# A change to a kernel

A Trainium2 kernel in raw Bass. Each change is traced through the code before it is run; then its result is given, and at the end why.

## The inputs

From the reference program:

~~~python
kernel_name = 'mk_flamingo_gated_d1_seqx_r2_793fd1'
~~~

The reference program's inputs, by name, type and shape:

~~~text
x: float32 [4, 1024, 1024]
ctx_1024: float32 [4, 1024, 512]
g_xattn: float32 [1]
g_ffn: float32 [1]
L0_xattn_in_proj_w: float32 [1024, 512]
L0_xattn_conv_w: float32 [1024, 4]
L0_xattn_conv_b: float32 [1024]
L0_xattn_x_proj_w: float32 [64, 1024]
L0_xattn_dt_proj_w: float32 [1024, 32]
L0_xattn_dt_proj_b: float32 [1024]
L0_xattn_A_log: float32 [1024, 16]
L0_xattn_D: float32 [1024]
L0_ffn_gate_w: float32 [32, 1024]
L0_ffn_gate_bias: float32 [32]
L0_ffn_w1: float32 [32, 1024, 512]
L0_ffn_w2: float32 [32, 512, 1024]
L0_ffn_w3: float32 [32, 1024, 512]
L0_ffn_shared_gate: float32 [1024, 1024]
L0_ffn_shared_up: float32 [1024, 1024]
L0_ffn_shared_down: float32 [1024, 1024]
~~~

## The kernel

This version passes the check below. Parts that the changes do not touch are left out, as marked.

~~~python
from contextlib import ExitStack
import concourse.bass as bass
from concourse import mybir
P = 128
B, L, DM = 4, 1024, 512
DI, NST, DR, DC = 1024, 16, 32, 4
H, F, FS = 1024, 512, 1024
NE, TOPK, NG, TG = 32, 4, 4, 2
CAP = 2 * (2 * 512 * TOPK // NE)
NT = B * L
SCALE, EPS = 2.0, 1e-5
ET = DI // P
KD = DM // P
KH = H // P
TT = NT // P
ST = NE * CAP // P
TPE = CAP // P
HB = 512
# ... lines 19 to 54 left out
class Steps:
    def __init__(self, eng, sem, per):
        self.eng, self.sem, self.per, self.n, self.turn = eng, sem, per, 0, 0
# ... lines 58 to 63 left out
    def then(self, ins, gate=None):
# ... lines 65 to 67 left out
        if gate is not None:
            self.eng.sem_inc(gate, 1)
# ... lines 70 to 77 left out
def mamba_inputs(nc, io, dr):
    with ExitStack() as ctx:
        sb = lambda name, shape, dt=F32: ctx.enter_context(nc.sbuf_tensor(name, shape, dt))
        sem = Semaphores(nc, ctx)
# ... lines 82 to 166 left out
        def _(sp):
            sp.dma_start(w_in[:], io["w_in"].rearrange("(k p) e -> p k e", p=P)).then_inc(s_w2, 16)
            def load_ctx(b):
                after(sp, s_psx, (b - 1) * ET)
                sp.dma_start(ctxT[:, bass.ds((b % 2) * KD * L, KD * L)].rearrange("p (k l) -> p k l", k=KD),
                             io["ctxT"][b].rearrange("(k p) l -> p k l", p=P)).then_inc(s_ctx, 16)
            load_ctx(0)
            for dst, src in ((w_x[:], io["w_x"].rearrange("(t p) k -> p t k", p=P)), (w_dt[:], io["w_dt"]),
                             (conv_w[:], io["conv_w"].rearrange("(t p) k -> p t k", p=P)),
                             (conv_b[:], io["conv_b"]), (dt_b[:], io["dt_b"]),
                             (a_neg[:], io["a_log_d"].rearrange("(t p) k -> p t k", p=P))):
                sp.dma_start(dst, src).then_inc(s_w, 16)
            def load_x(b, et, q):
                after(sp, s_szst[et % 2], (b * (ET // 2) + et // 2) * 16)
                sp.dma_start(xz[:, et % 2, :], io["x"][b, et * P:(et + 1) * P, :]).then_inc(s_xz[et % 2], 16)
# ... lines 182 to 253 left out
        def _(act):
# ... lines 255 to 257 left out
            def low_rank(b):
                act.wait_ge(s_xp, b * ET + ET)
                after(act, s_xdst, b * 32)
                act.activation(xd[:, :], psD[:, :], ACT.Copy).then_inc(s_xd, 1)
# ... lines 262 to 266 left out
            def z_silu(b, et, q):
                act.wait_ge(s_z, q + 1)
                act.activation(xz[:, et % 2, :], xz[:, et % 2, :], ACT.Silu, bias=rstd[:, et % 2, 1:2],
                               scale=rstd[:, et % 2, 0:1]).then_inc(s_sz, 1)
            def pad(b, et, q):
                act.wait_ge(s_psx, q + 1)
                after(act, s_conv, q - 1)
                act.activation(xpad[:, et % 2, DC - 1:DC - 1 + L], psX[et % 2][:, :], ACT.Copy).then_inc(s_pad, 1)
            def softplus(b, et, q):
                act.wait_ge(s_dt, q + 1)
                after(act, s_st[et % SR], (b * (ET // SR) + et // SR) * 32)
                act.activation(rbuf[:, et % SR, :], psT[:, :], ACT.Relu, bias=dt_b[:, et:et + 1])
                act.activation(ebuf[:, et % SR, :], psT[:, :], ACT.Abs, bias=dt_b[:, et:et + 1]).then_inc(s_abs, 1)
                if et % 2:
# ... lines 281 to 285 left out
                    for e in (et - 1, et):
                        act.activation(lbuf[:, e % SR, :], ebuf[:, e % SR, :], ACT.Ln, bias=1.0).then_inc(s_ln, 1)
# ... lines 288 to 296 left out
        def _(dve):
# ... lines 298 to 323 left out
            def correction(b, et, q):
# ... lines 325 to 328 left out
                cs.then(dve.tensor_scalar(c, ebuf[:, et % SR, :], 1.0, 1.0, ALU.add, ALU.subtract))
                dve.tensor_tensor(c, ebuf[:, et % SR, :], c, ALU.subtract).then_inc(s_cor, 1)
# ... lines 331 to 351 left out
def selective_scan(nc, io, dr):
    with ExitStack() as ctx:
        sb = lambda name, shape, dt=F32: ctx.enter_context(nc.sbuf_tensor(name, shape, dt))
        sem = Semaphores(nc, ctx)
        NU = B * ET
        HR, IR = 4, 4
        HALF = ET // 2
        GATED, SPREAD, COPIED, SKIPPED = 1, (3, 6), 10, 10
        ident = sb("ident2", [P, P])
        skip = sb("skip", [P, P])
        gate = sb("gate2", [P, 1])
# ... lines 363 to 370 left out
        dbu = sb("dbu", [P, IR, L])
# ... lines 372 to 377 left out
        s_c = sem("p2_constants")
# ... lines 379 to 396 left out
        def _(sp):
# ... lines 398 to 401 left out
            def load_bc(b, n):
                sp.dma_start(bc[:, n], dr["bc"][b, n].partition_broadcast(P)).then_inc(s_bc[n], 16)
# ... lines 404 to 406 left out
            sp.dma_start(ident[:], io["ident"]).then_inc(s_c, 16)
            sp.dma_start(gate[:], io["g_x"].partition_broadcast(P)).then_inc(s_c, 16)
# ... lines 409 to 413 left out
            def batch(b):
                for et in range(ET):
# ... lines 416 to 421 left out
                    for n in range(NST):
# ... lines 423 to 425 left out
                        if n == SPREAD[1]:
                            after(sp, s_tr, 2 * i)
                            sp.dma_start(xl[:], io["x"][b].rearrange("(t p) (e c) -> e p t c", p=P, c=P)[et])\
# ... lines 429 to 441 left out
        def _(act):
            act.wait_ge(s_c, 32)
            act.activation(gate[:], gate[:], ACT.Tanh).then_inc(s_gate, 1)
            def copy_out(i):
                act.wait_ge(s_tr, 2 * i + 2)
                after(act, s_xst, i * 16)
                act.activation(xo[:], pst[:], ACT.Copy).then_inc(s_x1, 1)
            def pair(j):
                for par in range(2):
# ... lines 451 to 453 left out
                    for n in range(NST):
                        after(act, s_scan, i * NST + n - 1)
                        act.activation(da[n % 2][:, :], dl[:, par, :], ACT.Exp, scale=ad[:, par, n:n + 1]).then_inc(s_da, 1)
                        if n == 2:
                            if not first:
                                act.wait_ge(s_ys, (i - 1) * NST + SKIPPED + 2)
                            act.activation(skip[:], ident[:], ACT.Copy, scale=ad[:, par, NST:NST + 1]).then_inc(s_skip, 1)
# ... lines 461 to 465 left out
        def _(pool):
            def pair(j):
                for par in range(2):
                    i = j * 2 + par
                    pool.wait_ge(s_ld[par], j * 48 + 48)
                    for n in range(NST):
                        pool.wait_ge(s_bc[n], (j // (ET // 2)) * 16 + 16)
                        after(pool, s_scan, i * NST + n - IR + 1)
                        pool.tensor_tensor(dbu[:, n % IR, :], du[:, par, :], bc[:, n, 0, :], ALU.mult).then_inc(s_dbu, 1)
            turns(pool, NU // 2, pair)
        @block.vector
        def _(dve):
# ... lines 478 to 481 left out
            def gate_unit(i):
# ... lines 483 to 485 left out
                dve.scalar_tensor_tensor(out=yt[:, :], in0=psy[:, :], scalar=gate[:, 0:1], in1=sz[:],
                                         op0=ALU.mult, op1=ALU.mult).then_inc(s_gated, 1)
            def pair(j):
                for par in range(2):
                    i = j * 2 + par
                    first = isinstance(j, int) and i == 0
                    for n in range(NST):
# ... lines 493 to 495 left out
                        dve.tensor_tensor_scan(h[:, n % HR, :], da[n % 2][:, :], dbu[:, n % IR, :], 0.0, ALU.mult,
# ... lines 497 to 508 left out
        def _(pe):
            pe.wait_ge(s_c, 32)
            def spread(i, half):
                if half == 0:
# ... lines 513 to 515 left out
                for t in range(half * HALF, (half + 1) * HALF):
                    pe.matmul(pst[:, t, :], yt[:, t * P:(t + 1) * P], ident[:], start=True, stop=False)
                    mm = pe.matmul(pst[:, t, :], ident[:], xl[:, t, :], start=False, stop=True)
                mm.then_inc(s_tr, 1)
            def pair(j):
                for par in range(2):
                    i = j * 2 + par
                    first = isinstance(j, int) and i == 0
                    for n in range(NST):
# ... lines 525 to 527 left out
                        for hb in range(2):
                            mm = pe.matmul(psy[:, hb * HB:(hb + 1) * HB], ident[:], hc[:, n % 2, hb * HB:(hb + 1) * HB],
# ... lines 530 to 534 left out
                            pe.wait_ge(s_skip, i + 1)
                            pe.wait_ge(s_ut, i * 16 + 16)
                            for hb in range(2):
                                pe.matmul(psy[:, hb * HB:(hb + 1) * HB], skip[:], ut[:, hb * HB:(hb + 1) * HB],
                                          start=False, stop=False)
            turns(pe, NU // 2, pair)
            spread(NU - 1, 0)
            spread(NU - 1, 1)
def shared_pass(nc, io, dr, part, slots, weights, out=None):
    route = part == 0
    with ExitStack() as ctx:
        nm = lambda name: f"{name}_s{part}"
        sb = lambda name, shape, dt=F32: ctx.enter_context(nc.sbuf_tensor(nm(name), shape, dt))
        ps = lambda name, shape: ctx.enter_context(nc.psum_tensor(nm(name), shape, F32))
        named = Semaphores(nc, ctx)
        sem = lambda name: named(nm(name))
        EG = NE // NG
        KF = HB // P
        WN = KH * HB
        raw = sb("raw", [P, 2, WN])
        wsp = sb("wsp", [P, 3, 2, WN], F32R)
        ident = sb("ident", [P, P])
        gate = sb("gate", [P, 1])
        xt = sb("xt", [P, 2, H])
        xn = sb("xn", [P, 2, H]) if route else xt
        xT = sb("xT", [P, 2, 2, KH, P], F32R)
        sg = sb("sg", [P, HB])
        hT = sb("hT", [P, 2, KF, P], F32R)
        ac = sb("ac", [P, 2, H])
        psG, psU = ps("psG", [P, HB]), ps("psU", [P, HB])
        psO, psX, psH = ps("psO", [P, H]), ps("psXT", [P, 2, 4, P]), ps("psH", [P, KF, P])
        if route:
            psR = ps("psR", [P, HB])
            tri = sb("tri", [P, P])
            ones = sb("ones", [P, P])
            iota = sb("iota", [P, NE])
            lower = sb("lower", [P, NG, NG])
            bias = sb("bias", [P, NE])
            gw = sb("gw", [P, KH, NE])
            xTf = sb("xTf", [P, 2, KH, P])
            gate2 = sb("gate_scaled", [P, 1])
            tok = sb("tok", [P, 2], I32)
            step = sb("token_step", [P, 1], I32)
            zero = sb("zero_table", [P, NE * CAP // P], I32)
            stats, mv, root, rstd = sb("stats", [P, 12]), sb("mv", [P, 2]), sb("root", [P, 2]), sb("rstd", [P, 1])
            th, scores, sc = sb("th", [P, NE]), sb("scores", [P, NE]), sb("sc", [P, NG, EG])
            gm, gs = sb("gm", [P, NG, 8]), sb("gs", [P, NG])
            gt, eq, rank = sb("gt", [P, NG, NG]), sb("eq", [P, NG, NG]), sb("rank", [P, NG])
            m8, i8, idx = sb("m8", [P, 8]), sb("i8", [P, 8], U32), sb("idx", [P, TOPK])
            oh, ow = sb("oh", [P, TOPK, NE]), sb("ow", [P, TOPK, NE])
            mask, run = sb("mask", [P, NE]), sb("run", [P, NE])
            w4, ws = sb("w4", [P, TOPK]), sb("ws", [P, 2])
            pos, over, sf = sb("pos", [P, TOPK]), sb("over", [P, TOPK]), sb("sf", [P, TOPK])
            si = sb("si", [P, 2, TOPK], I32)
        else:
            x1t = sb("x1t", [P, 2, H])
# ... lines 591 to 596 stand in the diff
        s_whi, s_wlo = sem("matrix_heads"), sem("matrix_rests")
        s_tanh = sem("gate_tanh")
        s_x = [sem(f"x_loaded{i}") for i in range(2)]
        s_acl = [sem(f"acc_loaded{i}") for i in range(2)]
        s_xnst = [sem(f"xn_stored{i}") for i in range(2)]
        s_acst = [sem(f"acc_stored{i}") for i in range(2)]
        s_xn, s_xtr, s_xhi, s_xlo = sem("xn"), sem("x_transposed"), sem("x_heads"), sem("x_rests")
        s_g, s_u, s_sg, s_h = sem("gate_product"), sem("up_product"), sem("silu"), sem("hidden")
        s_htr, s_hhi, s_hlo = sem("hidden_transposed"), sem("hidden_heads"), sem("hidden_rests")
        s_d = sem("down_product")
        if route:
            s_ac = sem("acc")
        if route:
            s_init, s_tab = sem("initialised"), sem("table_zero")
            s_sct = [sem(f"tokens_scattered{i}") for i in range(2)]
            s_tok, s_ch, s_ln, s_fence = sem("token_ids"), sem("dve_steps"), sem("norm_steps"), sem("dve_gate")
            s_lg, s_th, s_mask, s_pos, s_posr = sem("logits"), sem("logits_tanh"), sem("mask"), sem("positions"), sem("pos_read")
            s_run = sem("queue_lengths")
            s_slot, s_carry = sem("slots"), sem("pool_carry")
        else:
            s_zero, s_si, s_carry = sem("rows_zero"), sem("gather_slots"), sem("pool_carry")
            s_y = [sem(f"rows_gathered{i}") for i in range(2)]
            s_half, s_sum = sem("half_added"), sem("sum_steps")
        block = ctx.enter_context(nc.Block())
        x1 = dr["x1"].rearrange("b (t p) h -> (b t) p h", p=P)
        if out is not None:
            o = out.rearrange("b (t p) h -> (b t) p h", p=P)
        xnd = dr["xn"].rearrange("(t p) h -> t p h", p=P)
        def split(j, par):
            t = j * 2 + par
            i = isinstance(t, int)
# ... lines 628 to 641 stand in the diff
                sp.wait_ge(*((s_ac, t + 1) if route else (s_sum, t * SUMS + SUMS)))
                sp.dma_start(dr["acc"][t] if route else o[t], ac[:, par, :]).then_inc(s_acst[par], 16)
# ... lines 644 to 653 stand in the diff
            def pair(j):
                for par in range(2):
                    t, first, early, last = split(j, par)
                    if not last:
                        after(sp, s_xn if route else s_xtr, t)
                        load(t + 1, 1 - par)
                    if route:
                        sp.wait_ge(s_xn, t + 1)
                        sp.dma_start(xnd[t], xn[:, par, :]).then_inc(s_xnst[par], 16)
                    if not early:
                        store(t - 2, par)
                    if not route:
                        after(sp, s_acst[par], j * 16)
                        sp.dma_start(ac[:, par, :], dr["acc"][t]).then_inc(s_acl[par], 16)
                        sp.dma_start(x1t[:, par, :], x1[t]).then_inc(s_acl[par], 16)
            turns(sp, TT // 2, pair, last=True)
            store(TT - 2, 0)
            store(TT - 1, 1)
            for s in (*(s_xnst if route else ()), *s_acst):
                sp.wait_ge(s, 16 * TT // 2)
        if route:
            @block.gpsimd
            def _(pool):
                pool.memset(ones[:], 1.0)
                pool.memset(run[:], 0.0)
                pool.memset(step[:], 2 * P)
                pool.memset(zero[:], 0).then_inc(s_init, 1)
                pool.wait_ge(s_tab, 16)
                pool.wait_ge(s_c, 16 * NC)
                def pair(j):
                    for par in range(2):
                        t, first, early, last = split(j, par)
                        if not (isinstance(j, int) and j == 0):
                            pool.wait_ge(s_sct[par], j * 16 * TOPK)
                            pool.tensor_tensor(tok[:, par:par + 1], tok[:, par:par + 1], step[:], ALU.add).then_inc(s_tok, 1)
                            pool.wait_ge(s_tok, t - 1)
                        pool.wait_ge(s_slot, t + 1)
                        pool.sem_inc(s_carry, 1)
                        for k in range(TOPK):
                            pool.indirect_dma_start(dr["tab"], bass.IndirectOffsetOnAxis(ap=si[:, par, k:k + 1], axis=0),
                                                    tok[:, par:par + 1], None, bounds_check=NE * CAP - 1,
                                                    oob_is_err=False).then_inc(s_sct[par], 16)
                turns(pool, TT // 2, pair)
                for s in s_sct:
                    pool.wait_ge(s, 16 * TOPK * TT // 2)
# ... lines 699 to 704 stand in the diff
                        t = j * 2 + par
                        after(pool, s_sum, (t - 2) * SUMS + TOPK if not isinstance(t, int) or t >= 2 else 0)
                        pool.tensor_copy(si[:, par, :], slots[:, bass.ds(t * TOPK, TOPK)]).then_inc(s_si, 1)
                        pool.wait_ge(s_si, t + 1)
                        pool.sem_inc(s_carry, 1)
                        for k in range(TOPK):
                            pool.indirect_dma_start(y[:, par, k, :], None, dr["ob"],
                                                    bass.IndirectOffsetOnAxis(ap=si[:, par, k:k + 1], axis=0),
                                                    bounds_check=NE * CAP - 1, oob_is_err=False).then_inc(s_y[par], 16)
                turns(pool, TT // 2, pair)
        @block.tensor
        def _(pe):
            pe.wait_ge(s_c, 16 * NC)
            if route:
                pe.wait_ge(s_init, 1)
            def x_transpose(t, par, j):
                if route:
                    pe.wait_ge(s_xn, t + 1)
                else:
                    pe.wait_ge(s_x[par], j * 16 + 16)
                after(pe, s_xlo, 2 * t)
                for k in range(KH):
                    mm = pe.transpose(psX[:, k // 4, k % 4, :], xn[:, par, k * P:(k + 1) * P], ident[:])
                mm.then_inc(s_xtr, 1)
            def product(dst, lhs, rhs, done):
                for n, (l, r) in enumerate(zip(lhs, rhs)):
                    pe.matmul(dst, l[0], r[0], start=(n == 0), stop=False)
                    pe.matmul(dst, l[0], r[1], start=False, stop=False)
                    mm = pe.matmul(dst, l[1], r[0], start=False, stop=(n == len(lhs) - 1))
                if done is not None:
                    mm.then_inc(done, 1)
            def up(dst, m, par, done):
                product(dst[:], [[xT[:, par, c, k, :] for c in range(2)] for k in range(KH)],
                        [[wsp[:, m, c, k * HB:(k + 1) * HB] for c in range(2)] for k in range(KH)], done)
            def down(t):
                pe.wait_ge(s_hlo, t + 1)
                after(pe, s_ac if route else s_half, t)
                for hb in range(H // HB):
                    product(psO[:, hb * HB:(hb + 1) * HB], [[hT[:, c, k, :] for c in range(2)] for k in range(KF)],
                            [[wsp[:, 2, c, k * H + hb * HB:k * H + (hb + 1) * HB] for c in range(2)] for k in range(KF)],
                            s_d if hb else None)
            def pair(j):
                for par in range(2):
# ... lines 748 to 754 stand in the diff
                        after(pe, s_posr, t)
                        for k in range(KH):
# ... lines 757 to 763 stand in the diff
                    up(psU, 1, par, s_u)
# ... lines 765 to 771 stand in the diff
                        pe.wait_ge(s_mask, t + 1)
                        if not first:
                            pe.wait_ge(s_run, t)
                        pe.matmul(psR[:, NE:2 * NE], tri[:], mask[:], start=True, stop=False)
                        pe.matmul(psR[:, NE:2 * NE], ones[:], run[:], start=False, stop=True).then_inc(s_pos, 1)
            def h_transpose(t):
                pe.wait_ge(s_h, t + 1)
                after(pe, s_hlo, t)
                for k in range(KF):
                    mm = pe.transpose(psH[:, k, :], sg[:, k * P:(k + 1) * P], ident[:])
                mm.then_inc(s_htr, 1)
            x_transpose(0, 0, 0)
            turns(pe, TT // 2, pair, last=True)
            h_transpose(TT - 1)
# ... lines 786 to 791 stand in the diff
                act.wait_ge(s_xtr, t + 1)
                after(act, s_u, t - 1)
                for hb in range(2):
                    ks = slice(4 * hb, 4 * hb + 4)
                    act.activation(xT[:, par, 0, ks, :], psX[:, hb], ACT.Copy).then_inc(s_xhi, 1)
                    if route:
                        act.activation(xTf[:, par, ks, :], psX[:, hb], ACT.Copy).then_inc(s_xhi, 1)
            def pair(j):
                for par in range(2):
                    t, first, early, last = split(j, par)
                    if route and not early:
                        scaled_out(t - 2, j - 1, par)
                    if route:
                        act.wait_ge(s_lg, t + 1)
                        if not first:
                            act.wait_ge(s_ch, (t - 1) * ROUTE + 1)
                        act.activation(th[:], psR[:, 0:NE], ACT.Tanh, scale=0.5).then_inc(s_th, 1)
                    if not first:
                        h_head(t - 1)
                    act.wait_ge(s_g, t + 1)
                    after(act, s_htr, t)
                    act.activation(sg[:], psG[:], ACT.Silu).then_inc(s_sg, 1)
                    if not last:
                        x_head(t + 1, 1 - par)
            def h_head(t):
                act.wait_ge(s_htr, t + 1)
                after(act, s_d, t)
                act.activation(hT[:, 0], psH[:], ACT.Copy).then_inc(s_hhi, 1)
            def scaled_out(t, j, par):
                act.wait_ge(s_d, t + 1)
                after(act, s_acst[par], j * 16)
# ... lines 823 to 830 stand in the diff
                scaled_out(TT - 2, TT // 2 - 1, 0)
            h_head(TT - 1)
            if route:
                scaled_out(TT - 1, TT // 2 - 1, 1)
        @block.vector
        def _(dve):
            f32 = lambda ap: ap.bitcast(F32)
            XH = 4 if route else 2
            def x_rest(t, par):
                for hb in range(2):
                    ks = slice(4 * hb, 4 * hb + 4)
                    dve.wait_ge(s_xhi, XH * t + XH // 2 * (hb + 1))
                    dve.tensor_tensor(xT[:, par, 1, ks, :], psX[:, hb], f32(xT[:, par, 0, ks, :]), ALU.subtract)\
                        .then_inc(s_xlo, 1)
            def h_rest(t):
                dve.wait_ge(s_hhi, t + 1)
                dve.tensor_tensor(hT[:, 1], psH[:], f32(hT[:, 0]), ALU.subtract).then_inc(s_hlo, 1)
            def multiply(t):
                dve.wait_ge(s_sg, t + 1)
                dve.wait_ge(s_u, t + 1)
                dve.tensor_tensor(sg[:], sg[:], psU[:], ALU.mult).then_inc(s_h, 1)
            def finish(t, j, par):
                dve.wait_ge(s_d, t + 1)
                dve.wait_ge(s_acl[par], j * 32 + 32)
                dve.scalar_tensor_tensor(out=x1t[:, par, :], in0=psO[:], scalar=gate[:, 0:1], in1=x1t[:, par, :],
                                         op0=ALU.mult, op1=ALU.add).then_inc(s_half, 1)
                dve.wait_ge(s_y[par], j * 16 * TOPK + 16 * TOPK)
                for k in range(TOPK):
                    if k:
                        dve.wait_ge(s_sum, t * SUMS + k)
                    dve.scalar_tensor_tensor(out=ac[:, par, :], in0=y[:, par, k, :], scalar=weights[:, bass.ds(t * TOPK + k, 1)],
                                             in1=ac[:, par, :], op0=ALU.mult, op1=ALU.add).then_inc(s_sum, 1)
                dve.wait_ge(s_half, t + 1)
                dve.wait_ge(s_sum, t * SUMS + TOPK)
                dve.tensor_tensor(ac[:, par, :], ac[:, par, :], x1t[:, par, :], ALU.add).then_inc(s_sum, 1)
            dve.wait_ge(s_c, 16 * NC)
            dve.wait_ge(s_tanh, 1)
            if route:
                st = Steps(dve, s_ch, ROUTE)
                ln = Steps(dve, s_ln, ROOT + 2)
            def norm(t, j, par):
                ln.start(t)
                after(dve, s_xn, t)
                dve.wait_ge(s_x[par], j * 16 + 16)
                dve.bn_stats(stats[:, 0:6], xt[:, par, 0:HB])
                ln.then(dve.bn_stats(stats[:, 6:12], xt[:, par, HB:H]), s_fence)
                ln.then(dve.bn_aggr(mv[:], stats[:]))
                inverse_root(ln, dve, rstd[:], mv[:, 1:2], root)
                after(dve, s_xtr, t - 1)
                after(dve, s_xnst[par], j * 16)
                dve.tensor_scalar(xn[:, par, :], xt[:, par, :], mv[:, 0:1], rstd[:], ALU.subtract,
                                  ALU.mult).then_inc(s_xn, 1)
                ln.end()
            def choose(t):
                st.start(t)
                dve.wait_ge(s_th, t + 1)
                scf = sc[:].rearrange("p g e -> p (g e)")
                st.then(dve.tensor_scalar(scores[:], th[:], 0.5, 0.5, ALU.mult, ALU.add))
                st.then(dve.tensor_tensor(scf, scores[:], bias[:], ALU.add), s_fence)
# ... lines 890 to 897 left out
                st.then(dve.tensor_tensor(eq[:], eq[:], lower[:], ALU.mult))
                st.then(dve.tensor_tensor(gt[:], gt[:], eq[:], ALU.add))
                st.then(dve.tensor_reduce(rank[:], gt[:], AX, ALU.add))
                st.then(dve.tensor_scalar(rank[:], rank[:], float(TG), None, ALU.is_lt))
                st.then(dve.tensor_tensor(sc[:], sc[:], rank[:].unsqueeze(2).to_broadcast([P, NG, EG]), ALU.mult), s_fence)
                st.then(dve.max(m8[:], scf), s_fence)
                st.then(dve.max_index(i8[:], m8[:], scf))
                st.then(dve.tensor_copy(idx[:], i8[:, 0:TOPK]))
                st.then(dve.tensor_tensor(oh[:], iota[:].unsqueeze(1).to_broadcast([P, TOPK, NE]),
                                          idx[:].unsqueeze(2).to_broadcast([P, TOPK, NE]), ALU.is_equal))
                after(dve, s_pos, t)
                dve.tensor_reduce(mask[:], oh[:].rearrange("p k e -> p e k"), AX, ALU.add).then_inc(s_mask, 1)
                st.then(dve.tensor_tensor(ow[:], oh[:], scores[:].unsqueeze(1).to_broadcast([P, TOPK, NE]), ALU.mult))
                st.then(dve.tensor_reduce(w4[:], ow[:], AX, ALU.add))
                st.then(dve.tensor_reduce(ws[:, 0:1], w4[:], AX, ALU.add))
                st.then(dve.tensor_scalar(ws[:, 0:1], ws[:, 0:1], 1e-20, None, ALU.add))
                st.then(dve.reciprocal(ws[:, 1:2], ws[:, 0:1]))
                st.then(dve.tensor_scalar(w4[:], w4[:], ws[:, 1:2], gate2[:, 0:1], ALU.mult, ALU.mult))
                assert st.n == CHOICE
            def queue(t, j, par):
                st.resume(t, CHOICE)
                dve.wait_ge(s_pos, t + 1)
                dve.tensor_tensor(ow[:], oh[:], psR[:, NE:2 * NE].unsqueeze(1).to_broadcast([P, TOPK, NE]),
                                  ALU.mult).then_inc(s_posr, 1)
                dve.wait_ge(s_mask, t + 1)
                dve.wait_ge(s_posr, t + 1)
                dve.tensor_tensor(run[:], run[:], mask[:], ALU.add).then_inc(s_run, 1)
                dve.wait_ge(s_run, t + 1)
                st.then(dve.tensor_reduce(pos[:], ow[:], AX, ALU.add))
                st.then(dve.tensor_scalar(over[:], pos[:], float(CAP), float(DROPPED), ALU.is_ge, ALU.mult))
                st.then(dve.scalar_tensor_tensor(out=sf[:], in0=idx[:], scalar=float(CAP), in1=pos[:], op0=ALU.mult,
                                                 op1=ALU.add))
                st.then(dve.tensor_tensor(sf[:], sf[:], over[:], ALU.add))
                after(dve, s_sct[par], j * 16 * TOPK)
                dve.tensor_copy(si[:, par, :], sf[:]).then_inc(s_slot, 1)
                dve.scalar_tensor_tensor(out=weights[:, bass.ds(t * TOPK, TOPK)], in0=pos[:], scalar=float(CAP), in1=w4[:],
                                         op0=ALU.is_lt, op1=ALU.mult)
                st.then(dve.tensor_copy(slots[:, bass.ds(t * TOPK, TOPK)], sf[:]))
                st.end()
            def pair(j):
                for par in range(2):
                    t, first, early, last = split(j, par)
                    if route and not last:
                        norm(t + 1, j + par, 1 - par)
                    if route and not first:
                        queue(t - 1, j - (par == 0), 1 - par)
                    if not route and not early:
                        finish(t - 2, j - 1, par)
                    if not first:
                        h_rest(t - 1)
                    if route:
                        choose(t)
                    if not last:
                        x_rest(t + 1, 1 - par)
                    multiply(t)
            if route:
                dve.wait_ge(s_init, 1)
                dve.tensor_scalar(gate2[:], gate[:], SCALE, None, ALU.mult)
# ... lines 956 to 966 stand in the diff
            else:
                finish(TT - 2, TT // 2 - 1, 0)
            h_rest(TT - 1)
            if not route:
                finish(TT - 1, TT // 2 - 1, 1)
def experts(nc, io, dr):
    with ExitStack() as ctx:
        sb = lambda name, shape, dt=F32: ctx.enter_context(nc.sbuf_tensor(name, shape, dt))
        ps = lambda name, shape: ctx.enter_context(nc.psum_tensor(name, shape, F32))
        sem = Semaphores(nc, ctx)
        KF = F // P
        WN = KH * F
        IR, WR, XT = 4, 4, 4
        raw = sb("raw", [P, 2, WN])
        wsp = sb("wsp", [P, WR, 2, WN], F32R)
        ident = sb("ident4", [P, P])
        ids = sb("ids", [P, IR], I32)
        xg = sb("xg", [P, TPE, H])
        xT = sb("xgT", [P, TPE, 2, KH, P], F32R)
        sg = sb("sg4", [P, TPE, F])
        hT = sb("hT4", [P, TPE, 2, KF, P], F32R)
        ob = sb("ob", [P, TPE, H])
        psG = [ps(f"psG4{t}", [P, F]) for t in range(TPE)]
        psU = [ps(f"psU4{t}", [P, F]) for t in range(TPE)]
        psO = [ps(f"psO4{t}", [P, HB]) for t in range(2)]
        psT = [ps(f"psT4{t}", [P, 4, P]) for t in range(2)]
        s_c = sem("p4_constants")
        s_raw = [sem(f"p4_matrix_loaded{i}") for i in range(2)]
        s_ids = [sem(f"p4_ids_loaded{i}") for i in range(IR)]
        s_gat = [sem(f"p4_rows_gathered{i}") for i in range(TPE)]
        s_obst = [sem(f"p4_rows_stored{i}") for i in range(TPE)]
        s_whi = sem("p4_matrix_heads")
        s_wlo = sem("p4_matrix_rests")
        s_tr = sem("p4_transposed")
        s_thi = sem("p4_transposed_heads")
        s_tlo = sem("p4_transposed_rests")
        s_g = sem("p4_gate_product")
        s_u = sem("p4_up_product")
        s_sg = sem("p4_silu")
        s_h = sem("p4_hidden")
        s_d = sem("p4_down_product")
        s_oa = sem("p4_out_first_half")
        s_ob = sem("p4_out_second_half")
        s_carry = sem("p4_pool_carry")
        block = ctx.enter_context(nc.Block())
        f32 = lambda ap: ap.bitcast(F32)
        ROUNDS = [("h", 0, 0), ("x", 0, 0), ("x", 0, 1), ("h", 1, 0), ("x", 1, 0), ("x", 1, 1)]
        NR = len(ROUNDS)
        HEAD = 2 * TPE
        def rounds(e):
            last = isinstance(e, int) and e == NE - 1
            kept = [r for r in ROUNDS if r[0] == "h" or not last]
            return [(kind, t, hb, HEAD + e * NR + n, n % 2) for n, (kind, t, hb) in enumerate(kept)]
        def four(body):
            def turn(j):
                for x in range(XT):
                    body(j * XT + x, j, x)
            return turn
        @block.sync
        def _(sp):
            tab = dr["tab"].rearrange("(s p) o -> s p o", p=P)
            def load_ids(s, r):
                sp.dma_start(ids[:, r:r + 1], tab[s]).then_inc(s_ids[r], 16)
            def load_matrix(e, j, x, m):
                c = (3 * x + m) % 2
                after(sp, s_wlo, 3 * e + m - 1)
# ... lines 1033 to 1042 stand in the diff
                load_matrix(e, j, x, 2)
                if not last:
                    nj, nx = (j, x + 1) if x + 1 < XT else (j + 1, 0)
                    load_matrix(e + 1, nj, nx, 0)
                for t in range(TPE):
                    if not first:
                        sp.wait_ge(s_oa, TPE * (e - 1) + t + 1)
                        sp.wait_ge(s_ob, TPE * (e - 1) + t + 1)
                        sp.dma_start(dr["ob"].rearrange("(s p) h -> s p h", p=P)[TPE * (e - 1) + t], ob[:, t, :])\
                            .then_inc(s_obst[t], 16)
                if not (isinstance(e, int) and e + 2 >= NE):
                    for t in range(TPE):
                        sp.wait_ge(s_gat[t], e * 16 + 16)
                        load_ids(TPE * (e + 2) + t, (TPE * x + t) % IR)
                if not last:
                    load_matrix(e + 1, nj, nx, 1)
            turns(sp, NE // XT, four(expert), last=True)
            for t in range(TPE):
                sp.wait_ge(s_oa, TPE * (NE - 1) + t + 1)
                sp.wait_ge(s_ob, TPE * (NE - 1) + t + 1)
                sp.dma_start(dr["ob"].rearrange("(s p) h -> s p h", p=P)[TPE * (NE - 1) + t], ob[:, t, :])\
                    .then_inc(s_obst[t], 16)
            for s in s_obst:
                sp.wait_ge(s, 16 * NE)
        @block.gpsimd
        def _(pool):
            def expert(e, j, x):
                for t in range(TPE):
                    pool.wait_ge(s_ids[(TPE * x + t) % IR], (e // 2) * 16 + 16)
                    if isinstance(e, int) and e < 2:
                        pool.wait_ge(s_tr, 2 * t + 2) if e else None
                    else:
                        pool.wait_ge(s_tr, HEAD + (e - 2) * NR + (3 if t == 0 else 6))
                    pool.sem_inc(s_carry, 1)
                    r = (TPE * x + t) % IR
                    pool.indirect_dma_start(xg[:, t, :], None, dr["xn"],
                                            bass.IndirectOffsetOnAxis(ap=ids[:, r:r + 1], axis=0),
                                            bounds_check=NT - 1, oob_is_err=False).then_inc(s_gat[t], 16)
            turns(pool, NE // XT, four(expert))
        @block.tensor
        def _(pe):
            pe.wait_ge(s_c, 16)
            def transpose_round(kind, t, hb, n, bank, e):
                if kind == "h":
                    pe.wait_ge(s_h, TPE * e + t + 1)
                else:
                    pe.wait_ge(s_gat[t], e * 16 + 16)
                after(pe, s_tlo, n - 1)
                src = sg[:, t, :] if kind == "h" else xg[:, t, hb * HB:(hb + 1) * HB]
                for k in range(4):
                    mm = pe.transpose(psT[bank][:, k, :], src[:, k * P:(k + 1) * P], ident[:])
                mm.then_inc(s_tr, 1)
            def product(dst, lhs, rhs, done):
                for n, (l, r) in enumerate(zip(lhs, rhs)):
                    pe.matmul(dst, l[0], r[0], start=(n == 0), stop=False)
                    pe.matmul(dst, l[0], r[1], start=False, stop=False)
                    mm = pe.matmul(dst, l[1], r[0], start=False, stop=(n == len(lhs) - 1))
                mm.then_inc(done, 1)
            def weights_of(x, m, k, c0):
                slot = (3 * x + m) % WR
                width = H if m == 2 else F
                return [wsp[:, slot, part, k * width + c0:k * width + c0 + HB] for part in range(2)]
            def expert(e, j, x):
                for m, dst, done, read in ((0, psG, s_g, s_sg), (1, psU, s_u, s_h)):
                    pe.wait_ge(s_wlo, 3 * e + m + 1)
                    for t in range(TPE):
# ... lines 1109 to 1111 left out
                        after(pe, read, TPE * (e - 1) + t + 1 if not (isinstance(e, int) and e == 0) else 0)
                        product(dst[t][:], [[xT[:, t, part, k, :] for part in range(2)] for k in range(KH)],
                                [weights_of(x, m, k, 0) for k in range(KH)], done)
                for kind, t, hb, n, bank in rounds(e):
                    transpose_round(kind, t, hb, n, bank, e if kind == "h" else e + 1)
                pe.wait_ge(s_wlo, 3 * e + 3)
                rest = {(kind, t): n for kind, t, hb, n, bank in rounds(e)}
                for t in range(TPE):
                    pe.wait_ge(s_tlo, rest["h", t] + 1)
                    for hb in range(2):
                        after(pe, (s_oa, s_ob)[hb], TPE * e + t)
                        product(psO[hb][:], [[hT[:, t, part, k, :] for part in range(2)] for k in range(KF)],
                                [weights_of(x, 2, k, hb * HB) for k in range(KF)], s_d)
# ... lines 1125 to 1127 left out
        def splits(eng, e, step):
            for kind, t, hb, n, bank in rounds(e):
                dst = hT[:, t, :, :, :] if kind == "h" else xT[:, t, :, 4 * hb:4 * hb + 4, :]
                step(kind, t, n, bank, dst, e)
        @block.scalar
        def _(act):
            def head(kind, t, n, bank, dst, e):
# ... lines 1135 to 1137 left out
                elif e is not None:
                    act.wait_ge(s_u, TPE * e + TPE)
                act.activation(dst[:, 0], psT[bank][:], ACT.Copy).then_inc(s_thi, 1)
            def matrix_head(e, j, x, m):
                c, slot = (3 * x + m) % 2, (3 * x + m) % WR
                act.wait_ge(s_raw[c], ((3 * e + m) // 2) * 16 + 16)
                if m == 0:
                    after(act, s_d, 4 * (e - 1) if not (isinstance(e, int) and e < 2) else 0)
                else:
                    after(act, (s_g, s_u)[m - 1], TPE * e)
                act.activation(wsp[:, slot, 0, :], raw[:, c, :], ACT.Copy).then_inc(s_whi, 1)
            def out_half(e, t):
                act.wait_ge(s_d, 4 * e + 2 * t + 1)
                after(act, s_obst[t], e * 16)
                act.activation(ob[:, t, 0:HB], psO[0][:], ACT.Copy).then_inc(s_oa, 1)
            def silu(e, t):
                act.wait_ge(s_g, TPE * e + t + 1)
# ... lines 1155 to 1157 left out
            def expert(e, j, x):
# ... lines 1159 to 1161 left out
                for t in range(TPE):
# ... lines 1163 to 1176 left out
        def _(dve):
            def rest(kind, t, n, bank, dst, e):
                dve.wait_ge(s_thi, n + 1)
                dve.tensor_tensor(dst[:, 1], psT[bank][:], f32(dst[:, 0]), ALU.subtract).then_inc(s_tlo, 1)
            def matrix_rest(e, j, x, m):
                c, slot = (3 * x + m) % 2, (3 * x + m) % WR
                dve.wait_ge(s_whi, 3 * e + m + 1)
                dve.tensor_tensor(wsp[:, slot, 1, :], raw[:, c, :], f32(wsp[:, slot, 0, :]), ALU.subtract).then_inc(s_wlo, 1)
# ... lines 1185 to 1188 left out
            def expert(e, j, x):
# ... lines 1190 to 1194 left out
                for t in range(TPE):
                    dve.wait_ge(s_sg, TPE * e + t + 1)
                    dve.wait_ge(s_u, TPE * e + t + 1)
# ... lines 1198 to 1208 left out
def program(nc, io, out):
# ... lines 1210 to 1214 left out
    mamba_inputs(nc, io, dr)
    selective_scan(nc, io, dr)
    with (nc.sbuf_tensor("slots", [P, TT * TOPK], I32) as slots, nc.sbuf_tensor("weights", [P, TT * TOPK], F32) as weights):
        shared_pass(nc, io, dr, 0, slots, weights)
        experts(nc, io, dr)
        shared_pass(nc, io, dr, 1, slots, weights, out)
def kernel(x, ctx_1024, g_xattn, g_ffn, L0_xattn_in_proj_w, L0_xattn_conv_w, L0_xattn_conv_b, L0_xattn_x_proj_w,
# ... lines 1222 to 1228 left out
    arrays = dict(
# ... lines 1230 to 1232 left out
        a_log_d=np.concatenate([np.asarray(L0_xattn_A_log), np.asarray(L0_xattn_D)[:, None]], 1), g_x=np.asarray(g_xattn), g_f=np.asarray(g_ffn),
        ident=np.eye(P, dtype=np.float32), tri=np.triu(np.ones((P, P), np.float32), 1),
        iota=np.arange(NE, dtype=np.float32), lower=np.tril(np.ones((NG, NG), np.float32), -1).reshape(-1),
        tok=(np.arange(P)[:, None] + P * np.arange(2)[None, :]).astype(np.int32), gate_w=t(L0_ffn_gate_w),
        gate_b=np.asarray(L0_ffn_gate_bias), w1=np.asarray(L0_ffn_w1), w2=np.asarray(L0_ffn_w2), w3=np.asarray(L0_ffn_w3),
        w_sg=np.asarray(L0_ffn_shared_gate), w_su=np.asarray(L0_ffn_shared_up), w_sd=np.asarray(L0_ffn_shared_down))
    nc = bacc.Bacc("TRN2", target_bir_lowering=False, num_devices=1)
    io = {k: nc.dram_tensor("in_" + k, a.shape, mybir.dt.from_np(a.dtype), kind="ExternalInput").ap()
          for k, a in arrays.items()}
    out = nc.dram_tensor("out", (B, L, H), F32, kind="ExternalOutput").ap()
    program(nc, io, out)
    r = run_bass_kernel_spmd(nc, [{"in_" + k: a for k, a in arrays.items()}], core_ids=[0])
    return r.results[0]["out"]
~~~

## The check

Each version is built for the chip and then run in the instruction-level simulator with its race detector on. The run must end, and the outputs must be finite and agree with the reference within bounds. A version can fail by a data race, a semaphore race, a deadlock, NaN or inf, wrong values, a read of memory that it has not written, or a refusal by the build. The simulator fills memory that was never written with NaN and refuses most reads of bytes that still belong to an earlier tile.

## Change 1, to the kernel above

~~~diff
--- before.py
+++ after.py
@@ -591,6 +591,7 @@
             y = raw[:].rearrange("p r (k h) -> p r k h", h=H)
             si = sb("si", [P, 2, TOPK], I32)
         SUMS = TOPK + 1
+        halves = (slice(0, WN // 2), slice(WN // 2, WN))
         NC = 8 if route else 2
         s_c = sem("constants")
         s_raw = [sem(f"matrix_loaded{i}") for i in range(2)]
@@ -628,14 +629,6 @@
             return t, i and t == 0, i and t < 2, i and t == TT - 1
         @block.sync
         def _(sp):
-            consts = [(ident[:], io["ident"]), (gate[:], io["g_f"].partition_broadcast(P))]
-            if route:
-                consts += [(tri[:], io["tri"]), (iota[:], io["iota"].partition_broadcast(P)),
-                           (lower[:].rearrange("p a b -> p (a b)"), io["lower"].partition_broadcast(P)),
-                           (bias[:], io["gate_b"].partition_broadcast(P)), (tok[:], io["tok"]),
-                           (gw[:], io["gate_w"].rearrange("(k p) e -> p k e", p=P))]
-            for dst, src in consts:
-                sp.dma_start(dst, src).then_inc(s_c, 16)
             def load(t, par):
                 sp.dma_start(xt[:, par, :], x1[t] if route else xnd[t]).then_inc(s_x[par], 16)
             def store(t, par):
@@ -644,10 +637,12 @@
             load(0, 0)
             cols = slice(part * HB, (part + 1) * HB)
             for m, src in enumerate((io["w_sg"][:, cols], io["w_su"][:, cols], io["w_sd"][cols, :])):
-                if m == 2:
-                    sp.wait_ge(s_wlo, 1)
-                sp.dma_start(raw[:, m % 2, :].rearrange("p (k f) -> p k f", k=KF if m == 2 else KH),
-                             src.rearrange("(k p) f -> p k f", p=P)).then_inc(s_raw[m % 2], 16)
+                blocks = (KF if m == 2 else KH) // 2
+                for half in range(2):
+                    if m == 2:
+                        sp.wait_ge(s_wlo, half + 1)
+                    sp.dma_start(raw[:, m % 2, halves[half]].rearrange("p (k f) -> p k f", k=blocks),
+                                 src.rearrange("(h k p) f -> h p k f", h=2, p=P)[half]).then_inc(s_raw[m % 2], 16)
             if route:
                 sp.wait_ge(s_init, 1)
                 sp.dma_start(dr["tab"].rearrange("(p s) o -> p (s o)", p=P), zero[:]).then_inc(s_tab, 16)
@@ -699,6 +694,8 @@
         else:
             @block.gpsimd
             def _(pool):
+                pool.wait_ge(s_wlo, 6)
+                pool.memset(y, 0.0).then_inc(s_zero, 1)
                 pool.wait_ge(s_zero, 1)
                 def pair(j):
                     for par in range(2):
@@ -748,7 +745,7 @@
                     t, first, early, last = split(j, par)
                     pe.wait_ge(s_xlo, 2 * t + 2)
                     if first:
-                        pe.wait_ge(s_wlo, 1)
+                        pe.wait_ge(s_wlo, 2)
                     after(pe, s_sg, t)
                     up(psG, 0, par, s_g)
                     if route:
@@ -757,7 +754,7 @@
                             mm = pe.matmul(psR[:, 0:NE], xTf[:, par, k, :], gw[:, k, :], start=(k == 0), stop=(k == KH - 1))
                         mm.then_inc(s_lg, 1)
                     if first:
-                        pe.wait_ge(s_wlo, 2)
+                        pe.wait_ge(s_wlo, 4)
                     else:
                         h_transpose(t - 1)
                     after(pe, s_h, t)
@@ -765,7 +762,7 @@
                     if not last:
                         x_transpose(t + 1, 1 - par, j + par)
                     if first:
-                        pe.wait_ge(s_wlo, 3)
+                        pe.wait_ge(s_wlo, 6)
                     else:
                         down(t - 1)
                     if route:
@@ -786,6 +783,14 @@
             down(TT - 1)
         @block.scalar
         def _(act):
+            consts = [(gate[:], io["g_f"].partition_broadcast(P)), (ident[:], io["ident"])]
+            if route:
+                consts += [(tri[:], io["tri"]), (iota[:], io["iota"].partition_broadcast(P)),
+                           (lower[:].rearrange("p a b -> p (a b)"), io["lower"].partition_broadcast(P)),
+                           (bias[:], io["gate_b"].partition_broadcast(P)), (tok[:], io["tok"]),
+                           (gw[:], io["gate_w"].rearrange("(k p) e -> p k e", p=P))]
+            for dst, src in consts:
+                act.dma_start(dst, src).then_inc(s_c, 16)
             act.wait_ge(s_c, 16 * NC)
             act.activation(gate[:], gate[:], ACT.Tanh).then_inc(s_tanh, 1)
             def x_head(t, par):
@@ -823,8 +828,9 @@
                 act.activation(ac[:, par, :], psO[:], ACT.Copy, scale=gate[:, 0:1]).then_inc(s_ac, 1)
             x_head(0, 0)
             for m in range(3):
-                act.wait_ge(s_raw[m % 2], 16 * (m // 2 + 1))
-                act.activation(wsp[:, m, 0, :], raw[:, m % 2, :], ACT.Copy).then_inc(s_whi, 1)
+                for half in range(2):
+                    act.wait_ge(s_raw[m % 2], 32 * (m // 2) + 16 * (half + 1))
+                    act.activation(wsp[:, m, 0, halves[half]], raw[:, m % 2, halves[half]], ACT.Copy).then_inc(s_whi, 1)
             act.wait_ge(s_tanh, 1)
             turns(act, TT // 2, pair, last=True, first=2)
             if route:
@@ -956,11 +962,10 @@
                 norm(0, 0, 0)
             x_rest(0, 0)
             for m in range(3):
-                dve.wait_ge(s_whi, m + 1)
-                dve.tensor_tensor(wsp[:, m, 1, :], raw[:, m % 2, :], f32(wsp[:, m, 0, :]), ALU.subtract).then_inc(s_wlo, 1)
-            if not route:
-                dve.wait_ge(s_wlo, 3)
-                dve.memset(y, 0.0).then_inc(s_zero, 1)
+                for half in range(2):
+                    dve.wait_ge(s_whi, 2 * m + half + 1)
+                    dve.tensor_tensor(wsp[:, m, 1, halves[half]], raw[:, m % 2, halves[half]],
+                                      f32(wsp[:, m, 0, halves[half]]), ALU.subtract).then_inc(s_wlo, 1)
             turns(dve, TT // 2, pair, last=True, first=2)
             if route:
                 queue(TT - 1, TT // 2 - 1, 1)
@@ -1033,10 +1038,12 @@
                 src = (io["w1"], io["w3"], io["w2"])[m][e]
                 sp.dma_start(raw[:, c, :].rearrange("p (k f) -> p k f", k=KF if m == 2 else KH),
                              src.rearrange("(k p) f -> p k f", p=P)).then_inc(s_raw[c], 16)
-            sp.dma_start(ident[:], io["ident"]).then_inc(s_c, 16)
-            for r in range(IR):
+            for r in range(TPE):
                 load_ids(r, r)
             load_matrix(0, 0, 0, 0)
+            sp.dma_start(ident[:], io["ident"]).then_inc(s_c, 16)
+            for r in range(TPE, IR):
+                load_ids(r, r)
             load_matrix(0, 0, 0, 1)
             def expert(e, j, x):
                 first, last = isinstance(e, int) and e == 0, isinstance(e, int) and e == NE - 1
~~~

### Trace

1. The diff, hunk by hunk.
 - `halves`: two slices of a WN row in `shared_pass`.
 - SP: the `consts` DMAs (sem `s_c`) are removed.
 - SP matrix load: each matrix comes as two DMAs into halves of `raw[:, m % 2]`, both on `s_raw[m % 2]`; for m = 2 each half waits on `s_wlo`.
 - Pool, non-route pass: `memset(y)` with `s_zero`, after `s_wlo` 6.
 - PE: thresholds on `s_wlo` go 1, 2, 3 to 2, 4, 6.
 - ACT: issues the `consts` DMAs, gate first.
 - ACT head loop: half-width copies, waits on `s_raw`, increments `s_whi`.
 - DVE rest loop: half-width subtracts on `s_whi`/`s_wlo`; its `memset(y)` is removed.
 - `experts`: SP order of `ident`, `ids`, matrix loads.

2. Shapes of the halves. WN = KH*HB = 8*512 = 4096, so the halves are 0:2048 and 2048:4096. For m = 0 and 1, `blocks` = 4, f = 512, and 4*512 = 2048. The source of 1024 rows splits as h=2, k=4, p=128, so half 1 begins at row 512, which is k block 4 of the old layout. For m = 2, `blocks` = 2, f = 1024, 2*1024 = 2048; the source of 512 rows splits as h=2, k=2, p=128. The layout PE reads, `k * HB` and `k * H`, is unchanged.

3. Constants on ACT. NC is 8 or 2, and the new list has 2 or 2+6 entries, so `s_c` ends at 16*NC. All consumers (`act`, `pe`, `dve`, the route `pool`) wait for the full `16 * NC`, so no partial count is used. Does ACT block itself? It issues the DMAs before its own wait, and nothing it awaits there depends on ACT compute. The Trainium skill's DMA page allows plain DMAs from ACT. This closes.

4. `s_wlo` and `s_whi` counts. DVE increments `s_wlo` once per half: m=0 gives 1, 2; m=1 gives 3, 4; m=2 gives 5, 6. PE waits 2, 4, 6 for gate, up and down weights, so each matrix is whole. ACT increments `s_whi` 1..6, and DVE waits `2 * m + half + 1` = 1..6. Each is incremented only by compute instructions of one engine, which complete in order, so these counts are unambiguous.

5. Overwrite of `raw[:, 0]` by m = 2. Half 0 waits `s_wlo` >= 1, which DVE posts after subtracting half 0 of m = 0; DVE had waited for ACT's read through `s_whi` >= 1. Half 1 waits `s_wlo` >= 2 likewise. The old readers of each half are done before its bytes are replaced, provided those readers themselves ran at the right time.

6. Is the ACT wait on `s_raw` sound? The lines are `sp.dma_start(raw[:, m % 2, halves[half]]...).then_inc(s_raw[m % 2], 16)` and `act.wait_ge(s_raw[m % 2], 32 * (m // 2) + 16 * (half + 1))`. By hand:
 - m=0, half 0: DMA A on `s_raw[0]`; ACT waits 16, then reads columns 0:2048.
 - m=0, half 1: DMA B on `s_raw[0]`; ACT waits 32, then reads 2048:4096.
 - m=1: DMAs C and D on `s_raw[1]`; waits 16 and 32.
 - m=2: DMAs E and F on `s_raw[0]`; waits 48 and 64.
 Between A and B on SP there is no wait: the only guard is `if m == 2`. Both are in flight together on the same semaphore, as are C and D.

7. Can the wait for 16 be met without A having landed? The Trainium skill's page on DMA says the sixteen counts of one DMA come from up to 16 engines that finish independently, and that when two DMAs in flight share one semaphore, a wait for the first one's total can pass on early counts from the second. It also says completion is not FIFO per issuing engine. With A at 15 and B at 1, `s_raw[0]` is 16 while one engine's share of A is still missing. ACT then reads `raw[:, 0, 0:2048]`. If DMAs instead post 16 at once, B may still finish first and meet the wait. Does SP's single queue order them? The same page denies completion order for two DMAs of one queue. No line closes this; it is a wait that different increments can meet.

8. The same for E. SP issues E once `s_wlo` >= 1, which follows from ACT passing 16, not 32. B may then still be in flight, so the wait for 32 on `s_raw[0]` can count E's increments in place of B's. C and D on `s_raw[1]` repeat step 7. Before the change, m = 0 and m = 2 shared `s_raw[0]`, but m = 2 was issued only after `s_wlo` >= 1, which implied the single m = 0 DMA had been waited for in full, so just one was in flight at a time.

9. Compared with the sums that are safe: `s_acl[par]` takes two DMAs per trip but DVE waits `j * 32 + 32`, both together; `s_sct` and `s_y` wait for all TOPK; `s_c` waits for all. The new `s_raw` waits alone among the printed changes take the intermediate total of two open DMAs.

10. Pool memset. `pool.wait_ge(s_wlo, 6)` follows DVE's last read of `raw`, and DVE's reads follow ACT's through `s_whi`. Pool memset targets SBUF fp32, legal. `pool.wait_ge(s_zero, 1)` then precedes the gathers into `y`, and DVE's read in `finish` waits `s_y[par]`, posted by those gathers, so the zeros are ordered too. Pool reaches its loop without needing DVE's pair loop beyond `s_sum` at t >= 2. No cycle appears.

11. `experts` order. CAP = 256, TPE = 2, IR = 4. `ids` 0 and 1 load first, then matrix 0, `ident`, `ids` 2 and 3, then matrix 1. Pool's e=0 waits `s_ids[0]`, `s_ids[1]`; e=1 waits `s_ids[2]`, `s_ids[3]`; PE waits `s_c` 16. Each has its own semaphore or one producer. Nothing in SP's order blocks, since the first two matrix loads have gates of at most 0.

12. Weighing. Layout, counts, the moved memset and the reordered loads hold. The unclosed place is `s_raw`: A and B in flight together, with a wait at 16 that either can satisfy, on the first trip of the first shared pass, on every schedule as a property of the program. The underlying read of `raw` could also be named as a data race, but its cause is the ambiguous semaphore count, which should be reported first. The forecast is a semaphore race.

Verdict before the run: it fails with a semaphore race (chance of passing: 10 in 100).

### Result

The version failed with a semaphore race.

~~~text
SemaphoreRace: Activation (I-6496) waits for semaphore $101 matrix_loaded0_s0 >= 16, which can be met by SP (I-5640) (incremented it to 16) and also by SP (I-5641) (incremented it to 32): on hardware the wait may pass after either.
~~~

## Trying a fix

Step 7 found this fault. `$101 matrix_loaded0_s0` is `s_raw[0]`; Activation I-6496 is the wait for 16, SP I-5640 is DMA A and I-5641 is B. A count per half is missing; step 8's pairs need it too.

~~~diff
--- before.py
+++ after.py
@@ -595,5 +595,5 @@
         NC = 8 if route else 2
         s_c = sem("constants")
-        s_raw = [sem(f"matrix_loaded{i}") for i in range(2)]
+        s_raw = [sem(f"matrix_loaded{i}") for i in range(4)]
         s_whi, s_wlo = sem("matrix_heads"), sem("matrix_rests")
         s_tanh = sem("gate_tanh")
@@ -643,5 +643,5 @@
                         sp.wait_ge(s_wlo, half + 1)
                     sp.dma_start(raw[:, m % 2, halves[half]].rearrange("p (k f) -> p k f", k=blocks),
-                                 src.rearrange("(h k p) f -> h p k f", h=2, p=P)[half]).then_inc(s_raw[m % 2], 16)
+                                 src.rearrange("(h k p) f -> h p k f", h=2, p=P)[half]).then_inc(s_raw[2 * (m % 2) + half], 16)
             if route:
                 sp.wait_ge(s_init, 1)
@@ -830,5 +830,5 @@
             for m in range(3):
                 for half in range(2):
-                    act.wait_ge(s_raw[m % 2], 32 * (m // 2) + 16 * (half + 1))
+                    act.wait_ge(s_raw[2 * (m % 2) + half], 16 * (m // 2 + 1))
                     act.activation(wsp[:, m, 0, halves[half]], raw[:, m % 2, halves[half]], ACT.Copy).then_inc(s_whi, 1)
             act.wait_ge(s_tanh, 1)
~~~

A, B, C and D now count on four separate semaphores. E and F reuse indices 0 and 1 for a total of 32, but each is issued after `s_wlo` shows that ACT passed the wait for the same half's first load. The patch needs two more semaphores per shared pass, which should fit. A second fault in the moved memset or the constants remains possible, but their waits hold by hand. Chance of passing: 88 in 100.

The patched version passed the check.

The run confirms that the patched version passes the check; it was not run on a chip. The patch cures the fault: each half counts on its own semaphore, so no wait can be filled by the other half. No wait is added, both halves may still be in flight, and every part of the change stays; the price is two semaphores per shared pass. The moved memset and constants were run only together with it, so no run tests them alone.

## Why change 1 failed

An increment that a wait did not count, but that could meet it in place of one that it counted, is safe only if it is ordered after that wait, or after the increments that the wait counted. The second half's DMA is ordered after neither, since both are issued back to back. The rule agrees with the message and with the Trainium skill's DMA page, which reports stale data on trn2 from such sharing; a chip would be exposed to that. Before the change, one DMA per matrix and `sp.wait_ge(s_wlo, 1)` protected these lines.

The trace in hindsight. The forecast was right. Step 6 decided it, by finding both halves of m = 0 open on `s_raw[0]` with a wait at 16, and step 7 supplied the rule. Step 9 holds as well: recounted, ACT's waits are 16, 32, 16, 32, 48, 64; those at 16, 16 and 48 take the total of the first of two halves while the second may be open, and the 32 on `s_raw[0]` can also be met with E's counts, as step 8 says. The result settles step 7's doubt for the m = 0 pair. Step 8's hazards and the m = 2 pair are not named by the message; the patched version has none of them.

To carry over. When several DMAs share a semaphore, as after one is split, check for each wait that every increment it does not count is ordered after the wait, or after the increments that it counts.
